# A change to a kernel

A Trainium2 kernel in raw Bass. Each change is traced through the code before it is run; then its result is given, and at the end why.

## The reference

~~~python
import numpy as np
import jax
import jax.numpy as jnp
def _softmax(x, axis=-1):
    return jax.nn.softmax(x, axis=axis)
def _gelu(x):
    return jax.nn.gelu(x, approximate=True)
def _silu(x):
    return jax.nn.silu(x)
def _sigmoid(x):
    return jax.nn.sigmoid(x)
def _layernorm(x, axis=-1, eps=1e-05):
    m = jnp.mean(x, axis=axis, keepdims=True)
    v = jnp.var(x, axis=axis, keepdims=True)
    return (x - m) / jnp.sqrt(v + eps)
def _scatter_add(tgt, idx, src, axis=0):
    return tgt.at[idx].add(src)
def _segment_sum(src, seg, n):
    return jax.ops.segment_sum(src, seg, n)
kernel_name = 'mk_gnn_ffn_d1_gnn_r8_0d09bc'
def setup_inputs(seed: int=0):
    np.random.seed(seed)
    _w = jnp.asarray
    def _rec_inputs():
        import jax
        import jax.numpy as jnp
        _gk = jax.random.key(seed)
        x = -0.000125 + 0.9999 * jax.random.normal(jax.random.fold_in(_gk, 1), (8192, 512), jnp.float32)
        src = jax.random.randint(jax.random.fold_in(_gk, 2), (131072,), 0, 8192, jnp.int32)
        dst = jax.random.randint(jax.random.fold_in(_gk, 3), (131072,), 0, 8192, jnp.int32)
        _o = jnp.argsort(dst, stable=True)
        src = src[_o]
        dst = dst[_o]
        edge_weight = jax.random.uniform(jax.random.fold_in(_gk, 12), (131072,), jnp.float32, 0.0, 0.999998)
        return (x, src, dst, edge_weight)
    x, src, dst, edge_weight = _rec_inputs()
    def _L0_gnn_setup():
        import jax, jax.numpy as jnp
        import numpy as np
        N_NODES = 8192
        N_EDGES = 65536
        FEAT_DIM = 512
        EMBED_DIM = 512
        key = jax.random.key(seed)
        k1, k2, k3, k4, k5 = jax.random.split(key, 5)
        x = jax.random.normal(k1, (N_NODES, FEAT_DIM), dtype=jnp.float32)
        limit = float(np.sqrt(6.0 / (EMBED_DIM + FEAT_DIM)))
        weight = jax.random.uniform(k2, (EMBED_DIM, FEAT_DIM), dtype=jnp.float32, minval=-limit, maxval=limit)
        row = jax.random.randint(k3, (N_EDGES,), 0, N_NODES, dtype=jnp.int64)
        col = jax.random.randint(k4, (N_EDGES,), 0, N_NODES, dtype=jnp.int64)
        vals = jax.random.uniform(k5, (N_EDGES,), dtype=jnp.float32)
        return {'x': x, 'weight': weight, 'row': row, 'col': col, 'vals': vals}
    _L0_gnn_all = _L0_gnn_setup()
    _L0_gnn_in = {k: v for k, v in _L0_gnn_all.items() if k in ('weight',)}
    del _L0_gnn_all
    def _L0_ffn_setup():
        import jax, jax.numpy as jnp
        import numpy as np
        MARK_AX = 0
        OP_MUL = 1
        OPCODE_BASE = 2
        ALU_LO, ALU_HI = (64, 80)
        AX_CARRY_LO, AX_CARRY_HI = (96, 112)
        OUTPUT_LO, OUTPUT_HI = (128, 144)
        NIB_A, NIB_B, RESULT, OP_START = (0, 1, 2, 3)
        GE_DIM = 160
        N_POS = 8
        N_LAYERS = 7
        OPCODE = 27
        def _decode_nibble(x16):
            return jnp.argmax(x16 > 0.5, axis=-1).astype(x16.dtype)
        key = jax.random.key(seed)
        k1, k2, k3 = jax.random.split(key, 3)
        x_bd = jax.random.uniform(k1, (4, 1024, 512), dtype=jnp.float32)
        W = jax.random.normal(k2, (N_LAYERS, GE_DIM, GE_DIM), dtype=jnp.float32) * 0.05
        b = jax.random.normal(k3, (N_LAYERS, GE_DIM), dtype=jnp.float32) * 0.01
        return {'x_bd': x_bd, 'W': W, 'b': b}
    _L0_ffn_all = _L0_ffn_setup()
    _L0_ffn_in = {k: v for k, v in _L0_ffn_all.items() if k in ('W', 'b')}
    del _L0_ffn_all
    return {'x': x, 'src': src, 'dst': dst, 'edge_weight': edge_weight, 'L0_gnn_weight': _L0_gnn_in['weight'], 'L0_ffn_W': _L0_ffn_in['W'], 'L0_ffn_b': _L0_ffn_in['b']}
def reference(x, src, dst, edge_weight, L0_gnn_weight, L0_ffn_W, L0_ffn_b):
    import jax
    import jax.numpy as jnp
    def _L0_gnn_ref(x, weight, row, col, vals):
        import jax, jax.numpy as jnp
        import numpy as np
        N_NODES = 8192
        N_EDGES = 65536
        FEAT_DIM = 512
        EMBED_DIM = 512
        h = jnp.einsum('nf,ef->ne', x, weight)
        msgs = vals[:, None] * h[col]
        out = jax.ops.segment_sum(msgs, row, num_segments=N_NODES)
        return out
    def _L0_ffn_ref(x_bd, W, b):
        import jax, jax.numpy as jnp
        import numpy as np
        MARK_AX = 0
        OP_MUL = 1
        OPCODE_BASE = 2
        ALU_LO, ALU_HI = (64, 80)
        AX_CARRY_LO, AX_CARRY_HI = (96, 112)
        OUTPUT_LO, OUTPUT_HI = (128, 144)
        NIB_A, NIB_B, RESULT, OP_START = (0, 1, 2, 3)
        GE_DIM = 160
        N_POS = 8
        N_LAYERS = 7
        OPCODE = 27
        def _decode_nibble(x16):
            return jnp.argmax(x16 > 0.5, axis=-1).astype(x16.dtype)
        B, S, D = x_bd.shape
        mask = (x_bd[..., MARK_AX] >= 0.5) & (x_bd[..., OP_MUL] >= 0.5)
        a_lo = _decode_nibble(x_bd[..., ALU_LO:ALU_LO + 16])
        a_hi = _decode_nibble(x_bd[..., ALU_HI:ALU_HI + 16])
        b_lo = _decode_nibble(x_bd[..., AX_CARRY_LO:AX_CARRY_LO + 16])
        b_hi = _decode_nibble(x_bd[..., AX_CARRY_HI:AX_CARRY_HI + 16])
        op_val = x_bd[..., OPCODE_BASE + OPCODE]
        x_ge = jnp.zeros((B, S, N_POS, GE_DIM), dtype=x_bd.dtype)
        x_ge = x_ge.at[..., 0, NIB_A].set(a_lo)
        x_ge = x_ge.at[..., 1, NIB_A].set(a_hi)
        x_ge = x_ge.at[..., 0, NIB_B].set(b_lo)
        x_ge = x_ge.at[..., 1, NIB_B].set(b_hi)
        x_ge = x_ge.at[..., :, OP_START + OPCODE].set(op_val[..., None])
        h = x_ge
        for i in range(N_LAYERS):
            h = jnp.einsum('bspd,ed->bspe', h, W[i]) + b[i]
            if i < N_LAYERS - 1:
                h = jax.nn.relu(h)
        res_lo = jnp.clip(jnp.round(h[..., 0, RESULT]), 0, 15).astype(jnp.int32)
        res_hi = jnp.clip(jnp.round(h[..., 1, RESULT]), 0, 15).astype(jnp.int32)
        m = mask[..., None].astype(x_bd.dtype)
        add_lo = 2.0 * jax.nn.one_hot(res_lo, 16, dtype=x_bd.dtype) * m
        add_hi = 2.0 * jax.nn.one_hot(res_hi, 16, dtype=x_bd.dtype) * m
        out = x_bd.at[..., OUTPUT_LO:OUTPUT_LO + 16].add(add_lo)
        out = out.at[..., OUTPUT_HI:OUTPUT_HI + 16].add(add_hi)
        return out
    x = x + _L0_gnn_ref(_layernorm(x, axis=-1), L0_gnn_weight, src, dst, edge_weight)
    x = x + _L0_ffn_ref(_layernorm(x, axis=-1)[None], L0_ffn_W, L0_ffn_b)[0]
    return x
_drawn_inputs = setup_inputs
def setup_inputs(seed=0):
    import zlib
    import numpy as np
    out = dict(_drawn_inputs(seed))
    spreads = {}
    factors = {}
    for name, (base, spread) in spreads.items():
        noise = np.random.default_rng([zlib.crc32(name.encode()), seed]).standard_normal(out[name].shape)
        drawn = base * np.exp(spread * noise) if base else spread * noise
        out[name] = jnp.asarray(drawn.astype(out[name].dtype))
    for name, factor in factors.items():
        out[name] = (out[name] * factor).astype(out[name].dtype)
    return out
~~~

## The kernel

This version passes the check below. Parts that the changes do not touch are left out, as marked.

~~~python
from contextlib import ExitStack
from itertools import chain, islice
import concourse.bass as bass
from concourse import mybir
F32 = mybir.dt.float32
I32 = mybir.dt.int32
I16 = mybir.dt.int16
BF16 = mybir.dt.bfloat16
ALU = mybir.AluOpType
ACT = mybir.ActivationFunctionType
AX_X = mybir.AxisListType.X
def gnn_ffn(nc, x, src, dst, edge_weight, gnn_w, ffn_w, ffn_b, out):
    P = 128
    N, D = x.shape
    E = src.shape[0]
    T = N // P
    KD = D // P
    PARTS = 4
    NC = E // (P * PARTS)
    NS = NC + T - 1
    NSP = NC + T
    AHEAD = 8
    MORE = 2 * AHEAD
# ... lines 24 to 36 stand in the diff
    GH = G // 2
    GP = 96
    LH = L - 2
    NT = 4
# ... lines 41 to 46 left out
    GS = 216
# ... lines 48 to 54 left out
    def sort_slots():
# ... lines 56 to 76 left out
        for what in ("maxima", "counts", "rows"):
            yield what + " summed", 0, 0
            for _ in range(TURN_SLOTS):
                yield "rest", 0, 0
            yield what, 0, 0
    TURNS = 2 * (QB - 7) - 1
# ... lines 83 to 92 stand in the diff
        for g in range(2):
            for at, (what, _, _) in enumerate(SORT_SLOTS):
                if g and vector > end - 12.0 and not is_open:
                    head = at
# ... lines 97 to 106 left out
                vector += vector_times.get(what, 0.0)
                inverts.append(0)
                while b < LOADS and (vector > start + (b * LT + 1) * tile or what in ON_TENSOR and b <= n // LT):
                    inverts[-1], b = inverts[-1] + 1, b + 1
        inverts[-1] += LOADS - b
# ... lines 112 to 125 stand in the diff
        def sb(name, shape, dt=F32):
            return ctx.enter_context(nc.sbuf_tensor(name, shape, dt))
        def sem(name):
            return ctx.enter_context(nc.semaphore(name))
        h_dram = nc.dram_tensor("h_rows", [N, D], F32, kind="Internal").ap()
        x1 = sb("x1", [P, T, D])
        EARLY = 2 * LH * 2 * GP + 4 * GP + 4 * 2 * GS
        AT_S = RING * D
        AT_EARLY = AT_S + SR * P
# ... lines 135 to 141 stand in the diff
            at = [start]
            def carve(n, dt=F32):
                at[0] += n
                assert at[0] <= end, (at[0], end)
                v = region[:, at[0] - n:at[0]]
                return v if dt == F32 else v.bitcast(dt)
            return carve
        carve = carver(0, AT_IOTA)
        w_load = carve(KD * D).rearrange("p (k f) -> p k f", k=KD)
# ... lines 151 to 156 left out
        carve = carver(AT_EARLY, AT_IOTA)
        all_fwT = carve(2 * LH * 2 * GP)[0:GP, :]
        fwT = all_fwT.rearrange("p (h l e) -> p h l e", h=2, l=LH)
        all_fw_in = carve(4 * GP)[0:GP, :]
# ... lines 161 to 163 left out
        iota_n = region[:, AT_IOTA:AT_DATA].bitcast(I16)
        carve = carver(AT_DATA, AT_SORT)
        dst_i = [carve(NC, I32) for _ in range(PARTS)]
        src_f = [carve(NC) for _ in range(PARTS)]
# ... lines 168 to 177 stand in the diff
        chunk_end = carve(NC).bitcast(I32)
        tile_end = carve(T).bitcast(I32)
        carve = carver(0, AT_EARLY)
# ... lines 181 to 200 left out
        carve = carver(AT_IOTA, AT_DATA)
        wide = max(SLOTS + P, PASSES * GS)
        both = carve(wide)
# ... lines 204 to 214 left out
        ident = sb("ident", [P, P])
        before = sb("before", [P, P])
# ... lines 217 to 225 left out
        w_sum = sb("w_sum", [P, 2 * KD])
# ... lines 227 to 235 left out
        bias = sb("bias", [GP, 2, L - 1])
        fw_out = sb("fw_out", [GP, 2])
        b_out = sb("b_out", [1, 1])
        psum = ctx.enter_context(nc.psum_tensor("psum", [P, 8 * D], F32))
        banks = psum[:, 0:AGG * D].rearrange("p (t f) -> p t f", t=AGG)
        def bank(i, n=1):
            return psum[:, i * D:(i + n) * D]
        XT_BANK, LOW_BANK, KEY_BANK, WEIGHT_BANK = 4, 4, 6, 7
        turned_keys = bank(KEY_BANK)[:, 0:NC]
        turned_weights = bank(WEIGHT_BANK)[:, 0:NC]
        counted = bank(WEIGHT_BANK)[:, NC:NC + T + 1]
        s_w = sem("w_loaded")
        s_edge = [[sem(f"{what}_loaded{g}") for what in ("src", "dst", "weight")] for g in range(PARTS)]
        s_x = [sem(f"x_loaded{i}") for i in range(LOADS)]
        s_const = sem("constants")
        s_v = sem("vector_steps")
        s_sort = [sem(f"sort_steps{g}") for g in range(PARTS)]
        s_turn_k = [sem(f"keys_turned_psum{g}") for g in range(PARTS)]
        s_turn_w = [sem(f"weights_turned_psum{g}") for g in range(PARTS)]
        s_key_in = [sem(f"keys_turned{g}") for g in range(PARTS)]
        s_wgt_in = [sem(f"weights_turned{g}") for g in range(PARTS)]
# ... lines 257 to 260 left out
        s_sum, s_wmean, s_wc = sem("row_sums"), sem("w_means"), sem("w_centred")
        s_wtr, s_wev = sem("w_transposed"), sem("w_evacuated")
# ... lines 263 to 265 left out
        s_hst = [sem(f"h_stored{u}") for u in range(4)]
# ... lines 267 to 275 left out
        s_fz = sem("ffn_in_cleared")
# ... lines 277 to 300 left out
        def counters(eng, *names):
            found = [ctx.enter_context(eng.register(name)) for name in names]
# ... lines 303 to 308 left out
        def ranges(g, i):
            first, last = max(0, i - NC + 1), min(T - 1, i)
            return ({"min_val": g * T + 1 + first, "max_val": g * T + 1 + last},
                    {"min_val": g * NC + 1 + i - last, "max_val": g * NC + 1 + i - first})
        def not_below_zero(eng, loaded, wanted):
            for of, to in zip(loaded, wanted):
# ... lines 315 to 321 stand in the diff
                if what == "turn":
                    if turns == turn:
                        break
                    turns += 1
# ... lines 326 to 340 left out
        def _(sp):
            def load_edges(g):
                for to, given, done_by in zip((src_f[g].bitcast(I32), dst_i[g], weight[g]), (src, dst, edge_weight), s_edge[g]):
                    sp.dma_start(to, given.rearrange("(g p t) -> g p t", g=PARTS, p=P)[g]).then_inc(done_by, 16)
            def load_x(i):
# ... lines 346 to 375 stand in the diff
            def landed(c):
                sp.wait_ge(s_gat[c % RING], 16 * (c // RING + 1))
                sp.sem_inc(s_landed, 1)
            def free(c):
                g, i = divmod(c, NC)
                if i == 0:
                    sp.wait_ge(s_tab, g + 1)
                if i % MORE == 0:
                    sp.reg_load(ends, chunk_end[row_of(g), i:i + MORE])
# ... lines 385 to 396 stand in the diff
                for k in range(h * (QT // NH), (h + 1) * (QT // NH)):
                    t = slice(k * NH, (k + 1) * NH)
                    sp.wait_ge(s_hot, k + 1)
                    sp.dma_start(out_v[:, t, 0:late], x1[:, t, 0:late]).then_inc(s_out, 16)
            for h in range(QUARTERS):
                t = slice(h * QT, (h + 1) * QT)
                sp.wait_ge(s_y, (h + 1) * QT)
                sp.dma_start(out_v[:, t, late:D], x1[:, t, late:D]).then_inc(s_out, 16)
# ... lines 405 to 407 left out
            sp.wait_ge(s_out, 16 * (QUARTERS + T // NH))
        @block.gpsimd
        def _(pool):
# ... lines 411 to 425 stand in the diff
            for c in range(CH):
                g, i = divmod(c, NC)
                if c >= RING:
                    pool.wait_ge(s_free, c - RING + 1)
# ... lines 430 to 434 left out
                ).then_inc(s_gat[c % RING], 16)
            for h in range(QUARTERS):
# ... lines 437 to 439 left out
                for n in range(h * QT, (h + 1) * QT):
                    pool.tensor_scalar(x1[:, n, :], x1[:, n, :], gain[:, n:n + 1], shift[:, n:n + 1],
                                       ALU.mult, ALU.add).then_inc(s_y, 1)
        @block.scalar
        def _(act):
            act.preload_act_table(ACT.Sqrt)
            act.wait_ge(s_w, 16)
            sums = [0]
            def row_sum(a, func, bias, into):
                if sums[0] > 1:
                    act.wait_ge(s_sum, sums[0] - 1)
                act.activation(junk[:, sums[0] % 2, :], a, func, bias=bias, accum_out=into).then_inc(s_sum, 1)
                sums[0] += 1
            for k in range(KD):
                row_sum(w_load[:, k, :], ACT.Copy, 0.0, w_sum[:, k:k + 1])
# ... lines 455 to 461 stand in the diff
                act.wait_ge(s_x[n // LT], 16)
                row_sum(x1[:, n, :], ACT.Copy, 0.0, x_sum[:, n:n + 1])
            def x_means(b):
# ... lines 465 to 474 left out
            def w_out(k):
                act.wait_ge(s_wtr, k + 1)
                act.activation(wT[:, k, :], bank(k), ACT.Copy).then_inc(s_wev, 1)
            def xT_out(n):
                act.wait_ge(s_tr, n + 1)
                if n >= 2:
                    act.wait_ge(s_mm, n - 1)
                act.activation(xT[:, n % 2, :, :].rearrange("p k n -> p (k n)"), bank(XT_BANK + n % 2), ACT.Copy
                               ).then_inc(s_tev, 1)
            def h_rows_out(n):
                act.wait_ge(s_mm, n + 1)
                if n % LT == 0:
                    act.wait_ge(s_rstd, n // LT + 1)
                if n >= 4:
                    act.wait_ge(s_hst[n % 4], 16 * (n // 4))
                act.activation(h_out[:, n % 4, :], bank(n % 4), ACT.Copy, scale=x_rstd[:, n:n + 1]).then_inc(s_hev, 1)
            turned_out = [0, 0]
            def turn_out(g):
                turn = turned_out[g]
                turned_out[g] += 1
                buffer = progress(turn)[1]
# ... lines 496 to 502 stand in the diff
                        turn_out(g)
            def statistics():
                for b in range(LOADS):
                    for n in range(b * LT, (b + 1) * LT):
# ... lines 507 to 514 left out
                    yield
            known = statistics()
            def some_statistics(units):
# ... lines 518 to 536 stand in the diff
                act.activation(bank((u + 1) % AGG), x1[:, u % T, :], ACT.Copy).then_inc(s_seed, 1)
            ends = counters(act, *[f"tile_end{k}" for k in range(AHEAD)])
            ended = counters(act, "tile_ended")
# ... lines 540 to 542 left out
            for u in range(PARTS * T):
# ... lines 544 to 549 left out
                act.wait_ge(s_const, 7)
                act.wait_ge(s_done, ended[0])
                if g < PARTS - 1:
                    act.activation(x1[:, n, :], bank((u + 1) % AGG), ACT.Copy).then_inc(s_agg, 1)
                else:
                    act.activation(x1[:, n, :], bank((u + 1) % AGG), ACT.Copy, accum_out=all_sum[:, n:n + 1]).then_inc(s_agg, 1)
                if u + AGG < PARTS * T:
                    seed(u + AGG)
                if g == PARTS - 1:
# ... lines 559 to 561 left out
                    act.activation(neg_mean[:, :], all_sum[:, n:n + 1], ACT.Copy, scale=-1.0 / D).then_inc(s_ev, 1)
# ... lines 563 to 569 left out
            for l in range(LH):
                for h in range(2):
                    last = act.activation(fwT[0:GH, h, l, :].rearrange("p (s e) -> p s e", s=2)[:, :, 0:GH],
# ... lines 573 to 576 left out
            base = [ctx.enter_context(act.register(f"abase{i}")) for i in range(NT)]
            layers, single = counters(act, "layers_wanted", "act_alone")
# ... lines 579 to 587 left out
            def layers_of_pass(between):
                for l in range(L - 1):
                    act.reg_add(layers, layers, 1)
                    for e in range(2):
                        act.wait_ge(s_fs[e], layers)
                        act.activation(act_f[:, l % 2, e, :], bank(2 * (l % 2) + e)[0:GP, 0:2 * GS], ACT.Relu,
                                       bias=bias[:, e, l:l + 1]).then_inc(s_fa[e], 1)
# ... lines 595 to 613 left out
        def _(dve):
            steps = [0]
            def step(ins):
# ... lines 617 to 620 left out
            dve.wait_ge(s_const, 2)
            dve.tensor_copy(part_f[:, :], part_i[:, :])
            step(dve.tensor_scalar(odd_i[:, :], part_i[:, :], 1, None, ALU.bitwise_and))
            step(dve.tensor_scalar(odd_sign[:, 1:2], odd_i[:, :], 2.0, -1.0, ALU.mult, ALU.add))
# ... lines 625 to 633 stand in the diff
                    if what == "pack":
                        dve.wait_ge(s_edge[g][0], 16)
                        dve.tensor_scalar(keys[1].bitcast(I32), src_f[g].bitcast(I32), KEY, 0x3C000000,
                                          ALU.logical_shift_left, ALU.bitwise_or).then_inc(s_sort[g], 1)
                        dve.wait_ge(s_edge[g][1], 16)
                        dve.wait_ge(s_sort[g], 1)
# ... lines 640 to 646 stand in the diff
                        if k == 1:
                            v = a.rearrange("p (b q) -> p b q", q=4)[:, :, 2:4]
                            dve.tensor_scalar(v, v, -1.0, None, ALU.mult).then_inc(s_sort[g], 1)
                        elif k < 7:
                            u = 1 << (k - 1)
                            v = a.rearrange("p (b q) -> p b q", q=4 * u)[:, :, u:3 * u]
                            dve.tensor_scalar(v, v, -1.0, None, ALU.mult).then_inc(s_sort[g], 1)
                        elif k == 7:
                            v = a.rearrange("p (b s q) -> p b s q", s=2, q=64)
                            dve.tensor_scalar(v[:, :, 0, :], v[:, :, 0, :], odd_sign[:, 0:1], None, ALU.mult)
                            dve.tensor_scalar(v[:, :, 1, :], v[:, :, 1, :], odd_sign[:, 1:2], None, ALU.mult
                                              ).then_inc(s_sort[g], 1)
                        else:
                            u = 1 << (k - 8)
                            v = a.rearrange("p (b q) -> p b q", q=min(4 * u, NC))[:, :, u:min(3 * u, NC)]
                            dve.tensor_scalar(v, v, -1.0, None, ALU.mult).then_inc(s_sort[g], 1)
# ... lines 663 to 700 stand in the diff
                                          ).then_inc(s_index, 1)
                    elif what == "source":
                        src_i = keys[1 - now].bitcast(I32)
                        step(dve.tensor_scalar(src_i, keys[now].bitcast(I32), KEY, N - 1,
# ... lines 705 to 716 left out
                    elif what == "counts":
                        dve.wait_ge(s_const, 7)
# ... lines 719 to 727 left out
                    elif what == "rows":
                        dve.wait_ge(s_stair[g], 3)
                        r = row_of(g)
                        for cols, summed in ((slice(0, NC), turned_keys[r, :]), (slice(NC, NSP), counted[r, 0:T])):
                            dve.tensor_scalar(tile_of[r, cols], summed, float(g * T + 1), None, ALU.add)
                        dve.scalar_tensor_tensor(chunk_end[r, :], turned_weights[r, :], float(g * NS + 1),
                                                 iota_n[r, 0:NC], ALU.add, ALU.add).then_inc(s_tab, 1)
# ... lines 735 to 746 stand in the diff
            minus_tile, of_step = counters(dve, "dve_minus_tile", "dve_chunk")
            def build(g, i):
                if i % MORE == 0:
                    dve.reg_load(walk, tile_of[row_of(g), i:i + MORE])
                of_tile, of_chunk = ranges(g, i)
                dve.reg_alu(minus_tile, walk[i % MORE], -1, ALU.mult)
                dve.reg_alu(of_step, minus_tile, g * T + 1 + g * NC + 1 + i, ALU.add)
                tile = dve.snap(walk[i % MORE], **of_tile)
                chunk = dve.snap(of_step, **of_chunk)
                slot = g * NS + i
                if slot >= SR:
                    dve.wait_ge(s_done, slot + 1 - SR)
                dve.scalar_tensor_tensor(spread[:, slot % SR, :], iota_n[:, bass.ds((tile - (g * T + 1)) * P, P)],
                                         src_f[g][:, bass.ds(chunk - (g * NC + 1), 1)],
# ... lines 761 to 777 stand in the diff
                dve.memset(cleared, 0.0)
            dve.memset(zero_row[:, :], 0.0)
            dve.memset(upto[:, :], 0.0).then_inc(s_rese, 1)
# ... lines 781 to 783 left out
            def done(ins):
# ... lines 785 to 791 left out
            dve.tensor_scalar(gain[:, :], all_rstd[:, :], 1.0, None, ALU.add).then_inc(s_gain, 1)
# ... lines 793 to 851 left out
            def add_hots(h):
                for half in range(QT // NH):
                    k = h * (QT // NH) + half
                    t = slice(k * NH, (k + 1) * NH)
                    for g in range(NH // NT):
                        dve.wait_ge(s_sp, k * (NH // NT) + g + 1)
                        for i in range(NT):
                            n = k * NH + g * NT + i
                            last = dve.scalar_tensor_tensor(junk_b[:, i * P:(i + 1) * P], iota_p[:, :], place[:, n:n + 1],
# ... lines 861 to 876 left out
                    dve.tensor_tensor(x1[:, t, OUT0:OUT0 + 32], x1[:, t, OUT0:OUT0 + 32],
                                      hot.rearrange("p t s j -> p t (s j)"), ALU.add).then_inc(s_hot, 1)
# ... lines 879 to 891 left out
                    find_features(h + 2)
                answers(h)
# ... lines 894 to 905 stand in the diff
                if n >= 2:
                    pe.wait_ge(s_tev, n - 1)
                for k in range(KD):
                    last = pe.transpose(bank(XT_BANK + n % 2)[:, k * P:(k + 1) * P], x1[:, n, k * P:(k + 1) * P], ident[:, :])
                last.then_inc(s_tr, 1)
            def multiply(n):
                pe.wait_ge(s_tev, n + 1)
                if n < 4:
                    pe.wait_ge(s_wev, KD)
                else:
                    pe.wait_ge(s_hev, n - 3)
                for k in range(KD):
                    last = pe.matmul(bank(n % 4), xT[:, n % 2, k, :], wT[:, k, :], start=(k == 0), stop=(k == KD - 1))
                last.then_inc(s_mm, 1)
# ... lines 920 to 935 stand in the diff
                pe.wait_ge(s_sort[g], steps)
                for b in range(NC // P):
                    last = pe.transpose(bank(KEY_BANK)[:, b * P:(b + 1) * P], keys[buffer][:, b * P:(b + 1) * P], ident[:, :])
                last.then_inc(s_stair[g], 1)
            def sum_counts(g):
# ... lines 941 to 945 left out
                for b in range(blocks):
                    last = pe.matmul(counted[0:T, T:T + 1], below[:, b * T:(b + 1) * T], ones[:, 0:1],
                                     start=(b == 0), stop=(b == blocks - 1))
                last.then_inc(s_stair[g], 1)
            def sum_rows(g):
                buffer = progress(TURNS)[1]
# ... lines 952 to 956 left out
            turned = [0] * PARTS
            def of_sort(g, what):
                if what == "turn":
                    turn_edges(g, turned[g])
                    turned[g] += 1
                elif what == "maxima summed":
                    turn_maxima(g)
                elif what == "counts summed":
                    sum_counts(g)
# ... lines 966 to 973 stand in the diff
                    if tile == n:
                        of_sort(g, what)
# ... lines 976 to 978 left out
            def add_step(g, i):
                if i == 0:
                    pe.wait_ge(s_tab, g + 1)
                if i % MORE == 0:
                    pe.reg_load(walk, tile_of[row_of(g), i:i + MORE])
                tile = walk[i % MORE]
                pe.reg_alu(minus_tile, tile, -1, ALU.mult)
                pe.reg_alu(chunk, minus_tile, g * T + 1 + g * NC + 1 + i, ALU.add)
                pe.reg_alu(chunk_wanted, chunk, 0, ALU.max)
                pe.reg_alu(tile_wanted, tile, 0, ALU.max)
                slot = g * NS + i
                pe.wait_ge(s_op, slot + 1)
                pe.wait_ge(s_landed, chunk_wanted)
                pe.wait_ge(s_seed, tile_wanted)
                pe.matmul(banks[:, bass.ds(pe.snap(tile_wanted) % AGG, 1), :].rearrange("p t f -> p (t f)"),
# ... lines 994 to 1005 stand in the diff
            pe.wait_ge(s_fw, 32)
            for l in range(LH):
                for d in range(2):
                    for e in range(2):
                        o = l * D + d * G + e * GH
                        last = pe.transpose(psum[0:GH, o:o + GH], fw_load[:, e, l, d * GH:(d + 1) * GH],
                                            ident[0:GH, 0:GH])
            last.then_inc(s_fwt, 1)
            pe.wait_ge(s_win, 16 * 12)
            pe.wait_ge(s_fb, 16 * 5)
            base = [ctx.enter_context(pe.register(f"pbase{i}")) for i in range(NT)]
            layers, pass_no, single = counters(pe, "layers_done", "passes_done", "pe_alone")
            def rank_quarter(h):
# ... lines 1019 to 1023 left out
                pe.matmul(bank(7)[:, QT:2 * QT], ones[:, :], marked[:, t], start=True, stop=True).then_inc(s_rank2, 1)
            def pack_tiles(h, g):
# ... lines 1026 to 1029 left out
                for i in range(NT):
                    last = pe.matmul(bank(5 + 2 * (g % 2))[0:5, i * P:(i + 1) * P], f_in[:, k * NT + i, :],
                                     slot_hot[:, g * NT + i, :], start=True, stop=True)
                last.then_inc(s_pk, 1)
            def spread_tiles(h, g):
# ... lines 1035 to 1037 left out
                for i in range(NT):
                    b = pe.snap(base[i], min_val=0, max_val=SLOTS)
                    last = pe.matmul(bank(6)[:, i * P:(i + 1) * P], ones_b[:, :], answer[:, bass.ds(b, P)],
                                     start=True, stop=True)
                last.then_inc(s_sp, 1)
            def one_pass(slots, between):
                for l in range(L - 1):
                    if l:
                        pe.reg_add(layers, layers, 1)
                    for e in range(2):
                        to = bank(2 * (l % 2) + e)[0:GP, 0:2 * GS]
                        rows = slice(e * GP, (e + 1) * GP)
                        if l == 0:
                            for s in range(2):
                                last = pe.matmul(to[:, s * GS:(s + 1) * GS], fw_in[:, s, rows], packed[:, slots],
                                                 start=True, stop=True)
                        else:
                            for d in range(2):
                                if e == 0:
                                    pe.wait_ge(s_fa[d], layers)
                                last = pe.matmul(to, fwT[:, d, l - 1, rows], act_f[:, (l - 1) % 2, d, :],
# ... lines 1059 to 1113 left out
~~~

## The check

Each version is built for the chip and then run in the instruction-level simulator with its race detector on. The run must end, and the outputs must be finite and agree with the reference within bounds. A version can fail by a data race, a semaphore race, a deadlock, NaN or inf, wrong values, a read of memory that it has not written, or a refusal by the build. The simulator fills memory that was never written with NaN and refuses most reads of bytes that still belong to an earlier tile. The race detector takes semaphore waits and drains, with what follows from them, as order. Queue order serves between TensorE's matmuls and transposes, except in the row-tile case below; on another engine it does not order a compute instruction's write after an earlier compute instruction's read, whatever the distance. It also counts as data races, when nothing orders them, two engines on one PSUM bank and 32-partition quadrant, reads included; two matmuls from different row tiles of one tiling mode into one bank and quadrant; and two Pool instructions in which different Q7 cores both read or both write the same 16 partitions, the cores being counted from each operand's start partition. A wait on an engine's compute instruction covers its earlier compute instructions. Most reads of SBUF or PSUM bytes last written under another tensor's name are refused, padding included.

## Change 1, to the kernel above

~~~diff
--- before.py
+++ after.py
@@ -24,13 +24,14 @@
     CH = PARTS * NC
     KEY = 13
     QB = (NC * P).bit_length() - 1
-    RING = 8
+    RING = 10
     SR = 8
     AGG = 4
     BEHIND = 2
     TURN_SLOTS = 6
     FFN_AT = 16
     LOADS = 16
+    FIRST_LOADS = 6
     LT = T // LOADS
     LAST_STEPS = 12
     L, G = ffn_w.shape[0], ffn_w.shape[1]
@@ -83,10 +84,11 @@
     SORT_SLOTS = list(sort_slots())
     ON_TENSOR = ("turn", "maxima summed", "counts summed", "rows summed")
     assert sum(what == "turn" for what, _, _ in SORT_SLOTS) == TURNS
+    assert sum(what == "weights" for what, _, _ in SORT_SLOTS) % 2 == 1
     def plan():
-        vector_times = {"pack": 6.0, "flip": 0.3, "keys": 0.6, "weights": 0.85, "turned": 1.9, "maxima": 2.5,
+        vector_times = {"pack": 6.0, "flip": 0.3, "keys": 0.65, "weights": 0.65, "turned": 1.9, "maxima": 2.5,
                         "counts": 2.0, "rows": 2.0, "index": 0.4, "source": 0.8}
-        turn, tile, start = 0.9, 3.75, 24.0
+        turn, tile, start = 0.9, 3.86, 15.5
         vector, tensor, n, behind, inverts, b = 3.0, start, 0, [], [], 0
         end = start + T * tile + turn * (TURNS + 3)
         head, is_open = 0, False
@@ -112,14 +114,18 @@
         return behind, inverts, head
     BEHIND_TILE, INVERTS, HEAD = plan()
     HEAD_TURNS = sum(what == "turn" for what, _, _ in SORT_SLOTS[:HEAD])
-    def slots_with_steps(g):
-        left = SORT_SLOTS[HEAD if g == 0 else 0:] if g + 1 < PARTS else []
-        share = {"keys": 1.0, "weights": 1.0, "turned": 1.2, "flip": 0.4, "rest": 0.5}
-        room = (NS - LAST_STEPS) / max(1.0, sum(share.get(what, 0.7) for what, _, _ in left))
-        found, at = [0] * NS, 0.0
-        for what, _, _ in left:
-            found[int(at * room)] += 1
-            at += share.get(what, 0.7)
+    def slots_with_steps():
+        left = [(g, slot) for g in range(1, PARTS) for slot in SORT_SLOTS[HEAD if g == 1 else 0:]]
+        def share(what):
+            return {"keys": 1.0, "weights": 0.9, "turned": 0.9, "flip": 0.4, "rest": 0.5}.get(what, 0.7)
+        shares = [share(what) for _, (what, _, _) in left]
+        room = ((PARTS - 1) * NS - LAST_STEPS) / sum(shares)
+        found, at = [0] * (PARTS * NS), 0.0
+        for (g, _), of_one in zip(left, shares):
+            step = int(at * room)
+            assert step < g * NS - LAST_STEPS
+            found[step] += 1
+            at += of_one
         return found
     ctx = ExitStack()
     with ctx:
@@ -135,7 +141,7 @@
         AT_IOTA = AT_EARLY + EARLY
         AT_DATA = AT_IOTA + N // 2
         AT_SORT = AT_DATA + PARTS * 3 * NC
-        AT_TAB = AT_SORT + 3 * NC + NC // 2
+        AT_TAB = AT_SORT + 4 * NC
         REGION = AT_TAB + NSP + NC + T
         region = sb("region", [P, REGION])
         def carver(start, end):
@@ -168,10 +174,10 @@
         weight = [carve(NC) for _ in range(PARTS)]
         carve = carver(AT_SORT, AT_TAB)
         keys = [carve(NC), carve(NC)]
-        rest = carve(NC + NC // 2)
+        rest = carve(2 * NC)
         swaps = [rest[:, i * NC // 2:(i + 1) * NC // 2].bitcast(I32) for i in range(2)]
-        low_kept = rest[:, NC:NC + NC // 2]
-        below = low_kept
+        other_weights = rest[:, NC:2 * NC]
+        below = other_weights[:, 0:NC // P * T]
         over = rest[0:T, 0:NSP]
         carve = carver(AT_TAB, REGION)
         tile_of = carve(NSP).bitcast(I32)
@@ -315,7 +321,10 @@
                 eng.reg_alu(to, of, 0, ALU.max)
         def row_of(g):
             return slice(32 * g, 32 * g + 1)
-        SORT_STEPS = {"pack": 2, "flip": 1, "keys": 3, "weights": 3}
+        SORT_STEPS = {"pack": 3, "flip": 1, "keys": 3, "weights": 2}
+        BY_SCALAR = (TURNS, HEAD_TURNS) + (0,) * (PARTS - 2)
+        def weights_of(g):
+            return other_weights, weight[g]
         def progress(turn):
             steps = turns = buffer = 0
             for what, _, _ in SORT_SLOTS:
@@ -346,30 +355,37 @@
                 n = T // LOADS
                 sp.dma_start(x1[:, i * n:(i + 1) * n, :],
                              x[i * n * P:(i + 1) * n * P, :].rearrange("(t p) f -> p t f", p=P)).then_inc(s_x[i], 16)
+            sp.dma_start(w_load, gnn_w.rearrange("(k p) f -> p k f", p=P)).then_inc(s_w, 16)
             load_edges(0)
-            sp.dma_start(w_load, gnn_w.rearrange("(k p) f -> p k f", p=P)).then_inc(s_w, 16)
-            for i in range(LOADS):
+            for i in range(FIRST_LOADS):
                 load_x(i)
-            for g in range(1, PARTS):
-                load_edges(g)
             for n in range(T):
                 sp.wait_ge(s_hev, n + 1)
                 sp.dma_start(h_dram[n * P:(n + 1) * P, :], h_out[:, n % 4, :]).then_inc(s_hst[n % 4], 16)
+                batch, left = divmod(n, LT)
+                if left == 0 and FIRST_LOADS + batch < LOADS:
+                    load_x(FIRST_LOADS + batch)
+                elif left == 0 and 0 < FIRST_LOADS + batch - LOADS + 1 < PARTS:
+                    load_edges(FIRST_LOADS + batch - LOADS + 1)
             def load_ffn():
                 sp.wait_ge(s_fz, 4)
                 for h in range(2):
                     sp.dma_start(fw_load[:, h, :, :], ffn_w[1:L - 1, h * GH:(h + 1) * GH, :].rearrange("l e d -> e l d")
                                  ).then_inc(s_fw, 16)
+                    yield
                 with nc.allow_non_contiguous_dma(reason="columns of the first layer, and the biases: a few hundred words"):
                     for r, s, c in ((0, 0, IN_A), (2, 0, IN_B), (4, 0, IN_OP), (1, 1, IN_A), (3, 1, IN_B), (4, 1, IN_OP)):
                         for h in range(2):
                             sp.dma_start(fw_in[r:r + 1, s, h * GP:h * GP + GH], ffn_w[0:1, h * GH:(h + 1) * GH, c]
                                          ).then_inc(s_win, 16)
+                            yield
                     for h in range(2):
                         e = slice(h * GH, (h + 1) * GH)
                         sp.dma_start(bias[0:GH, h, :], ffn_b[0:L - 1, e].rearrange("l e -> e l")).then_inc(s_fb, 16)
+                        yield
                         sp.dma_start(fw_out[0:GH, h:h + 1], ffn_w[L - 1, RESULT:RESULT + 1, e].rearrange("a e -> e a")
                                      ).then_inc(s_fb, 16)
+                        yield
                     sp.dma_start(b_out[:, :], ffn_b[L - 1:L, RESULT:RESULT + 1]).then_inc(s_fb, 16)
             ends = counters(sp, *[f"chunk_end{k}" for k in range(MORE)])
             ended = counters(sp, "chunk_ended")
@@ -385,12 +401,13 @@
                 not_below_zero(sp, ends[i % MORE:i % MORE + 1], ended)
                 sp.wait_ge(s_done, ended[0])
                 sp.sem_inc(s_free, 1)
+            ffn = load_ffn()
             for c in range(CH):
                 landed(c)
                 if c >= BEHIND:
                     free(c - BEHIND)
-                if c == FFN_AT:
-                    load_ffn()
+                if c >= FFN_AT and c % 2 == 0:
+                    next(ffn, None)
             out_v = out.rearrange("(t p) f -> p t f", p=P)
             late = OUT0 + 32
             def store_hots(h):
@@ -411,15 +428,15 @@
             pool.iota(iota_p[:, :], [[1, P]], base=0, channel_multiplier=0,
                       allow_small_or_imprecise_dtypes=True).then_inc(s_const, 1)
             pool.iota(part_i[:, :], [[0, 1]], base=0, channel_multiplier=1).then_inc(s_const, 1)
+            pool.iota(iota_n, [[1, N]], base=0, channel_multiplier=0,
+                      allow_small_or_imprecise_dtypes=True).then_inc(s_const, 1)
             pool.memset(ones[:, :], 1.0).then_inc(s_const, 1)
-            pool.wait_ge(s_const, 3)
+            pool.wait_ge(s_const, 4)
             pool.affine_select(out=ident[:, :], in_=ones[:, :], compare_op=ALU.is_equal, fill=0.0, base=0,
                                pattern=[[1, P]], channel_multiplier=-1).then_inc(s_const, 1)
             pool.affine_select(out=before[:, :], in_=ones[:, :], compare_op=ALU.is_gt, fill=0.0, base=0,
                                pattern=[[1, P]], channel_multiplier=-1).then_inc(s_const, 1)
             pool.iota(rev[:, :], [[0, 4], [-1, 16]], base=16, channel_multiplier=0,
-                      allow_small_or_imprecise_dtypes=True).then_inc(s_const, 1)
-            pool.iota(iota_n, [[1, N]], base=0, channel_multiplier=0,
                       allow_small_or_imprecise_dtypes=True).then_inc(s_const, 1)
             for u in range(4):
                 pool.wait_ge(s_hst[u], 16 * (T // 4))
@@ -455,7 +472,7 @@
             act.wait_ge(s_sum, sums[0])
             act.activation(w_sum[:, KD:2 * KD], w_sum[:, 0:KD], ACT.Copy, scale=-1.0 / D).then_inc(s_wmean, 1)
             act.wait_ge(s_wmean, 1)
-            for k in range(KD):
+            for k in range(KD // 2):
                 act.activation(w_load[:, k, :], w_load[:, k, :], ACT.Identity, bias=w_sum[:, KD + k:KD + k + 1]
                                ).then_inc(s_wc, 1)
             def x_sums(n):
@@ -496,7 +513,7 @@
                 act.wait_ge(s_turn_k[g], turn + 1)
                 act.activation(keys[buffer], turned_keys, ACT.Copy).then_inc(s_key_in[g], 1)
                 act.wait_ge(s_turn_w[g], turn + 1)
-                act.activation(weight[g], turned_weights, ACT.Copy).then_inc(s_wgt_in[g], 1)
+                act.activation(weights_of(g)[buffer], turned_weights, ACT.Copy).then_inc(s_wgt_in[g], 1)
             def turns_out(n):
                 for tile, g, what in BEHIND_TILE:
                     if tile == n and what == "turn":
@@ -518,19 +535,25 @@
                 for _ in range(units):
                     next(known, None)
             act.wait_ge(s_v, 1)
+            xT_out(0)
             for k in range(KD):
                 w_out(k)
+            xT_out(1)
             some_statistics(LT)
-            xT_out(0)
+            xT_out(2)
             some_statistics(LT + 2)
+            xT_out(3)
             for n in range(T):
-                if n:
+                if n > 3:
                     xT_out(n)
-                    h_rows_out(n - 1)
-                    turns_out(n - 1)
-                some_statistics(3)
-            h_rows_out(T - 1)
-            turns_out(T - 1)
+                if n > 1:
+                    h_rows_out(n - 2)
+                    turns_out(n - 2)
+                if n > 2:
+                    some_statistics(4 if n == 3 else 3)
+            for n in range(T - 2, T):
+                h_rows_out(n)
+                turns_out(n)
             def seed(u):
                 if u >= AGG:
                     act.wait_ge(s_agg, u - AGG + 1)
@@ -625,9 +648,12 @@
             step(dve.tensor_scalar(odd_sign[:, 0:1], odd_sign[:, 1:2], -1.0, None, ALU.mult))
             def sort_edges(g):
                 done = turns = now = half = 0
+                weights = weights_of(g)
+                keys_now, weights_now = keys[0], weights[0]
+                def both(a, j):
+                    return a.rearrange("p (b s d) -> p b s d", s=2, d=1 << (j if j < 7 else j - 7))
                 def pairs(a, j):
-                    v = a.rearrange("p (b s d) -> p b s d", s=2, d=1 << (j if j < 7 else j - 7))
-                    return v[:, :, 0, :], v[:, :, 1, :]
+                    return both(a, j)[:, :, 0, :], both(a, j)[:, :, 1, :]
                 def single(a, j):
                     return a.rearrange("p (b d) -> p b d", d=1 << (j if j < 7 else j - 7))
                 for what, k, j in SORT_SLOTS:
@@ -640,7 +666,8 @@
                         dve.tensor_tensor(keys[0].bitcast(I32), keys[1].bitcast(I32), dst_i[g], ALU.bitwise_or
                                           ).then_inc(s_sort[g], 1)
                         dve.wait_ge(s_edge[g][2], 16)
-                        done += 2
+                        dve.tensor_copy(weights_now, weight[g]).then_inc(s_sort[g], 1)
+                        done += 3
                     elif what == "flip":
                         a = keys[now]
                         dve.wait_ge(s_sort[g], done)
@@ -663,38 +690,40 @@
                         done += 1
                         dve.wait_ge(s_sort[g], done)
                     elif what == "keys":
-                        low, high = pairs(keys[now], j)
+                        low, high = pairs(keys_now, j)
                         to_low, to_high = pairs(keys[1 - now], j)
-                        low_w, high_w = pairs(weight[g], j)
                         swap = single(swaps[half], j)
-                        kept = single(low_kept, j)
                         dve.wait_ge(s_sort[g], done - 1)
                         dve.tensor_tensor(swap, low, high, ALU.is_gt).then_inc(s_sort[g], 1)
-                        if turns:
+                        if turns > BY_SCALAR[g]:
+                            dve.wait_ge(s_turn_w[g], turns)
+                        elif turns:
                             dve.wait_ge(s_wgt_in[g], turns)
                         dve.wait_ge(s_sort[g], done)
-                        dve.tensor_copy(kept, low_w).then_inc(s_sort[g], 1)
+                        dve.tensor_copy(weights[1 - now], weights_now).then_inc(s_sort[g], 1)
                         dve.wait_ge(s_sort[g], done + 1)
                         dve.tensor_tensor(to_low, low, high, ALU.min).then_inc(s_sort[g], 1)
                         done += 3
                     elif what == "weights":
                         dve.wait_ge(s_sort[g], done - 1)
-                        dve.copy_predicated(low_w, swap, high_w).then_inc(s_sort[g], 1)
+                        dve.tensor_tensor(to_high, low, high, ALU.max).then_inc(s_sort[g], 1)
                         dve.wait_ge(s_sort[g], done)
-                        dve.tensor_tensor(to_high, low, high, ALU.max).then_inc(s_sort[g], 1)
-                        dve.wait_ge(s_sort[g], done + 1)
-                        dve.copy_predicated(high_w, swap, kept).then_inc(s_sort[g], 1)
-                        done += 3
+                        dve.copy_predicated(both(weights[1 - now], j),
+                                            swap.unsqueeze(2).to_broadcast(both(weights_now, j).shape),
+                                            both(weights_now, j)[:, :, ::-1, :]).then_inc(s_sort[g], 1)
+                        done += 2
                         now = 1 - now
                         half = 1 - half
+                        keys_now, weights_now = keys[now], weights[now]
                     elif what == "turned":
                         turns += 1
-                        if turns > (TURNS, HEAD_TURNS, 0, 0)[g]:
+                        if turns <= BY_SCALAR[g]:
+                            dve.wait_ge(s_key_in[g], turns)
+                        else:
+                            weights_now = turned_weights
                             dve.wait_ge(s_turn_k[g], turns)
-                            dve.tensor_copy(keys[now], turned_keys).then_inc(s_key_in[g], 1)
-                            dve.wait_ge(s_turn_w[g], turns)
-                            dve.tensor_copy(weight[g], turned_weights).then_inc(s_wgt_in[g], 1)
-                        dve.wait_ge(s_key_in[g], turns)
+                            dve.tensor_copy(keys_now, turned_keys).then_inc(s_key_in[g], 1)
+                            dve.wait_ge(s_key_in[g], turns)
                     elif what == "index":
                         dve.wait_ge(s_sort[g], done)
                         dve.tensor_scalar(dst_i[g], keys[now].bitcast(I32), N - 1, None, ALU.bitwise_and
@@ -735,12 +764,19 @@
                         dve.wait_ge(s_tab, g + 1)
                     yield what
             inverted = [0]
+            centred = [False]
             def invert(b):
                 dve.wait_ge(s_sd, b + 1)
                 dve.reciprocal(x_rstd[:, b * LT:(b + 1) * LT], x_sd[:, b * LT:(b + 1) * LT]).then_inc(s_rstd, 1)
                 inverted[0] += 1
             second = sort_edges(1)
             for what, ready in zip(chain(sort_edges(0), islice(second, HEAD)), INVERTS):
+                if not centred[0]:
+                    dve.wait_ge(s_wmean, 1)
+                    for k in range(KD // 2, KD):
+                        dve.tensor_scalar(w_load[:, k, :], w_load[:, k, :], w_sum[:, KD + k:KD + k + 1], None, ALU.add
+                                          ).then_inc(s_wc, 1)
+                    centred[0] = True
                 for _ in range(ready):
                     invert(inverted[0])
             walk = counters(dve, *[f"dve_tile{k}" for k in range(MORE)])
@@ -761,17 +797,16 @@
                                          weight[g][:, bass.ds(chunk - (g * NC + 1), 1)].to_broadcast([P, P]),
                                          ALU.is_equal, ALU.mult).then_inc(s_op, 1)
             dve.wait_ge(s_mm, T)
-            for g in range(PARTS):
-                following = second if g == 0 else sort_edges(g + 1)
-                for i, slots in enumerate(slots_with_steps(g)):
-                    build(g, i)
-                    for _ in range(slots):
-                        next(following)
-                    if g == 0 and i == SR:
-                        for u in range(4):
-                            dve.wait_ge(s_hst[u], 16 * (T // 4))
-                        for cleared in (all_fwT, all_fw_in, bias.rearrange("p h l -> p (h l)"), fw_out[:, :]):
-                            dve.memset(cleared, 0.0).then_inc(s_fz, 1)
+            for u in range(4):
+                dve.wait_ge(s_hst[u], 16 * (T // 4))
+            following = chain(second, *[sort_edges(g) for g in range(2, PARTS)])
+            for at, slots in enumerate(slots_with_steps()):
+                build(*divmod(at, NS))
+                for _ in range(slots):
+                    next(following)
+                if at == SR:
+                    for cleared in (all_fwT, all_fw_in, bias.rearrange("p h l -> p (h l)"), fw_out[:, :]):
+                        dve.memset(cleared, 0.0).then_inc(s_fz, 1)
             go, = counters(dve, "dve_live")
             dve.wait_ge(s_ev, 2 * T)
             for cleared in (packed, answer):
@@ -894,12 +929,13 @@
             add_hots(QUARTERS - 1)
         @block.tensor
         def _(pe):
-            pe.wait_ge(s_const, 4)
-            pe.wait_ge(s_wc, KD)
-            for k in range(KD):
-                for j in range(KD):
-                    last = pe.transpose(bank(k)[:, j * P:(j + 1) * P], w_load[:, j, k * P:(k + 1) * P], ident[:, :])
-                last.then_inc(s_wtr, 1)
+            pe.wait_ge(s_const, 5)
+            def turn_w():
+                pe.wait_ge(s_wc, KD)
+                for k in range(KD):
+                    for j in range(KD):
+                        last = pe.transpose(bank(k)[:, j * P:(j + 1) * P], w_load[:, j, k * P:(k + 1) * P], ident[:, :])
+                    last.then_inc(s_wtr, 1)
             def turn_x(n):
                 if n % LT == 0:
                     pe.wait_ge(s_x[n // LT], 16)
@@ -920,16 +956,17 @@
             def turn_edges(g, turn):
                 steps, buffer = progress(turn)
                 pe.wait_ge(s_sort[g], steps - 1)
-                if turn or g:
-                    pe.wait_ge(s_key_in[g if turn else g - 1], turn if turn else TURNS)
+                if 0 < turn <= BY_SCALAR[g]:
+                    pe.wait_ge(s_key_in[g], turn)
                 for b in range(NC // P):
                     last = pe.transpose(bank(KEY_BANK)[:, b * P:(b + 1) * P], keys[buffer][:, b * P:(b + 1) * P], ident[:, :])
                 last.then_inc(s_turn_k[g], 1)
                 pe.wait_ge(s_sort[g], steps)
-                if turn or g:
-                    pe.wait_ge(s_wgt_in[g if turn else g - 1], turn if turn else TURNS)
+                if 0 < turn <= BY_SCALAR[g]:
+                    pe.wait_ge(s_wgt_in[g], turn)
                 for b in range(NC // P):
-                    last = pe.transpose(bank(WEIGHT_BANK)[:, b * P:(b + 1) * P], weight[g][:, b * P:(b + 1) * P], ident[:, :])
+                    last = pe.transpose(bank(WEIGHT_BANK)[:, b * P:(b + 1) * P],
+                                        weights_of(g)[buffer][:, b * P:(b + 1) * P], ident[:, :])
                 last.then_inc(s_turn_w[g], 1)
             def turn_maxima(g):
                 steps, buffer = progress(TURNS)
@@ -966,8 +1003,10 @@
                 elif what == "rows summed":
                     sum_rows(g)
             turn_x(0)
+            turn_x(1)
+            turn_w()
             for n in range(T):
-                if n + 1 < T:
+                if 0 < n < T - 1:
                     turn_x(n + 1)
                 multiply(n)
                 for tile, g, what in BEHIND_TILE:
@@ -994,12 +1033,12 @@
                           spread[:, slot % SR, :],
                           gathered[:, bass.ds(pe.snap(chunk_wanted) % RING, 1), :].rearrange("p s f -> p (s f)"),
                           start=False, stop=True, skip_group_check=True).then_inc(s_done, 1)
-            for g in range(PARTS):
-                following = islice(SORT_SLOTS, HEAD if g == 0 else 0, None)
-                for i, slots in enumerate(slots_with_steps(g)):
-                    add_step(g, i)
-                    for what, _, _ in islice(following, slots):
-                        of_sort(g + 1, what)
+            following = chain.from_iterable(((g, what) for what, _, _ in SORT_SLOTS[HEAD if g == 1 else 0:])
+                                            for g in range(1, PARTS))
+            for at, slots in enumerate(slots_with_steps()):
+                add_step(*divmod(at, NS))
+                for of_part, what in islice(following, slots):
+                    of_sort(of_part, what)
             assert turned == [TURNS] * PARTS
             go, = counters(pe, "pe_live")
             pe.wait_ge(s_x1, 1)
~~~

### Trace

1. Hunks in order.
- `RING` 8→10, `FIRST_LOADS = 6`.
- An odd-count assert and new `plan` times.
- `slots_with_steps` spans all parts.
- `AT_TAB` +128 words; `rest` is `2 * NC`, and `other_weights` and `below` are recarved.
- `SORT_STEPS`, `BY_SCALAR`, `weights_of`.
- SP: `w_load` goes first, x and edge loads are staggered, `load_ffn` is a generator.
- Pool: `iota_n` moves up, so `s_const` is renumbered.
- ACT: half of the centring, `weights_of(g)[buffer]` as target, h rows two tiles behind.
- DVE: ping-pong weights, PSUM weights read directly, the other half of the centring, one chained sort, earlier `s_hst` waits.
- PE: `turn_w` after two `turn_x`, fewer turn waits, a chained sort.

2. Sizes: T=64, KD=4, NC=256, NS=319, NSP=320, LT=4, QB=15, TURNS=15. Fifteen turns fit a bitonic sort whose last stage stops after j=7. That gives 120-7=113 exchanges, which is odd. The new assert then holds, and the last weights land in `weights[1]`, which is `weight[g]`, as `build` expects.

3. Exchange with `done`=D. `is_gt` waits D-1, the previous `max`, and posts D+1. The weight copy waits D, the previous predicated copy, and posts D+2. `min` waits D+1 and posts D+3. `max` waits D+2 and posts D+4. The predicated copy waits D+3 and posts D+5, so swap and copied weights are complete. The next `is_gt` waits D+4, so both key halves are complete. `pack` posts 3, matching `done += 3` and `SORT_STEPS`. Values: low takes high where swap is set, and the `::-1` view does the reverse for high. `max` and `min` write disjoint halves. This closes.

4. After a turn, could PE overwrite bank 7 while DVE still reads it? In DVE-handled turns, the copy and the predicated copy read `turned_weights` after `s_turn_w`. The next `turn_edges` waits for `s_sort` at `steps - 1` and `steps`, and those increments follow the readers. For ACT-handled turns the `0 < turn <= BY_SCALAR[g]` waits remain. Turn 0 of a later part follows `rows`, which waits `s_stair[g]` 3 and precedes that part's `pack` on DVE. Only one VectorE input lies in PSUM, within the limit in the Trainium skill's PSUM page.

5. `other_weights` holds the new pack copy. Can PE still be reading `below` or `over` there? `s_stair[g]` at 3 is waited before the next part's pack. The overlap of `over` (rest 0:320) with `below` (rest 256:384) has the same columns as before.

6. Early aliases: with ring 10, `spread` starts at 5120 and may overlie `h_out` where it lay elsewhere before. The carve lines are left out. The `s_hst` waits for every store now stand before the first `build`. Each store follows `h_rows_out`, so both ACT work and PE reads are behind them. Pool waits for the same stores before gathers.

7. Tile pipeline. PE: turn_x(0), turn_x(1), turn_w, multiply(0); then turn_x(2), multiply(1). ACT: xT_out(0), four `w_out`, xT_out(1), xT_out(2) needing `s_mm` 1, xT_out(3) needing 2. multiply(0) needs `s_tev` 1 and `s_wev` 4, both available. multiply(4) needs `s_hev` 1, produced at ACT n=2. In the middle, xT_out(n) needs multiply(n-2), whose `s_hev` n-5 has passed. Last, h rows 62 and 63 follow the loop. No cycle.

8. Does ACT block on `s_rstd` before issuing its own statistics? The units per batch are partly left out; LT then LT+2 suggest ten. At n=2, ten units are issued, so batch 0 is done. At n=6, 10+4+3+3=20, exactly two batches. At n=10 there are 32, against 30. In total 194 cover 160. This fits.

9. `turns_out(m)` now follows `xT_out(m + 2)`, which needs PE to finish every sort item at tile m. Two turns in one tile up to T - 3 would deadlock. Between two turns lies vector time (turned 1.9 plus an exchange), so a plan that advances tiles would likely separate them. The advance itself is left out. A turn at m+1 comes after turn_x(m+2), which is safe.

10. Staggered loads: x batch 6 follows `s_hev` 1, and batch 15 follows tile 36, while its statistics start near ACT loop 48. Edges 1 follow tile 40, needing eleven inverts. Part 0's vector time is about 3+6+147+4+28+8=196, and the invert for batch 10 comes after 15.5+41·3.86=174. So DVE has issued it before blocking on part 1's pack. FFN: 18 yields over hundreds of even chunks; `s_fz` comes from build 8. All loads complete.

11. Centring: ACT does k=0,1, DVE does k=2,3 after `s_wmean`, which covers the ACT reads. The only printed wait, `KD`, is met by all four increments together. Constants: ones is number 4, `ident` 5, `iota_n` 3, total 7; the waits of 4, 5 and 7 agree.

12. Chained sorts: the share formula must finish part 1 before step 307. Were the head 0.4 of a part, the end would be about 0.6/2.6·945=218. Part 2's sort then overlaps part 0's builds, but `src_f[g]`, `weight[g]` and the table rows at 32g are separate. `s_tab` still rises in part order. DVE and PE consume identical lists.

13. Space: region = 6144+4032+4096+3072+1024+640 = 19008 words, 76032 bytes; `x1` is 131072. The sum is 207104 of about 212,800, leaving about 5,700 bytes for the small tensors. Four [P, P] tensors take at most about 2048, and the six vectors of 256 bytes 1.5 KB. Several declarations are left out, so the total stays near the limit but unproven. `% RING` with 10 is also no longer a power of two; the Trainium skill does not say how it lowers.

14. The riskiest new access is the direct PSUM weight read across a turn. It closes through `pe.wait_ge(s_sort[g], steps)`. Remaining doubts are build matters: space, modulo 10, and the reversed view. No printed line yields a fault, so a pass is forecast.

Verdict before the run: it passes the check (chance of passing: 72 in 100).

### Result

The version passed the check. It also gave the right result on a Trainium2 chip.

## Why change 1 passed

A near version gave wrong values:

~~~text
output 0 (8192, 512): relative error 4.565e-01 (under 2e-2 is asked for); farthest at (6093, 81): -0.43210476636886597 for 33.9732551574707
~~~

From that version to this one:

~~~diff
--- before.py
+++ after.py
@@ -85,4 +85,5 @@
     ON_TENSOR = ("turn", "maxima summed", "counts summed", "rows summed")
     assert sum(what == "turn" for what, _, _ in SORT_SLOTS) == TURNS
+    assert sum(what == "weights" for what, _, _ in SORT_SLOTS) % 2 == 1
     def plan():
         vector_times = {"pack": 6.0, "flip": 0.3, "keys": 0.65, "weights": 0.65, "turned": 1.9, "maxima": 2.5,
@@ -321,8 +322,8 @@
         def row_of(g):
             return slice(32 * g, 32 * g + 1)
-        SORT_STEPS = {"pack": 2, "flip": 1, "keys": 3, "weights": 2}
+        SORT_STEPS = {"pack": 3, "flip": 1, "keys": 3, "weights": 2}
         BY_SCALAR = (TURNS, HEAD_TURNS) + (0,) * (PARTS - 2)
         def weights_of(g):
-            return weight[g], other_weights
+            return other_weights, weight[g]
         def progress(turn):
             steps = turns = buffer = 0
@@ -666,5 +667,6 @@
                                           ).then_inc(s_sort[g], 1)
                         dve.wait_ge(s_edge[g][2], 16)
-                        done += 2
+                        dve.tensor_copy(weights_now, weight[g]).then_inc(s_sort[g], 1)
+                        done += 3
                     elif what == "flip":
                         a = keys[now]
~~~

The easiest place to break is which buffer holds the weights when a part's sort ends. Each "weights" slot writes `weights[1 - now]` and flips `now`. The count of such slots is odd, which the new assert checks and the build accepted, so the last exchange writes index 1. `build` reads `weight[g]`, so index 1 must be `weight[g]`: `return other_weights, weight[g]` does that. Since the sort then starts from index 0, `dve.tensor_copy(weights_now, weight[g])` seeds it, with `SORT_STEPS` and `done` raised to 3 for the added increment.

The near version had `return weight[g], other_weights`. It ended with the sorted weights in `other_weights`, while `weight[g]` kept the state before the last exchange. The sources, taken from `keys[now]`, had been through that exchange. Every pair it swapped therefore met the other edge's weight. That yields finite, wrong sums, as the message's relative error of 4.565e-01 shows, and no race. The message names no buffer, but these lines are the whole difference. The rule comes from the code: the parity of the exchanges picks the final buffer, and the reader is fixed to one name.

The trace in hindsight. The forecast was right. Step 2 decided it: 120-7=113 exchanges, odd, so the result lands in `weight[g]`. Step 3 closed the seed copy by matching 3 increments with `done += 3`. Step 14 ranked the PSUM read as riskiest, though the near version broke on buffer parity.

Recounted: 19008 words, 76032 bytes, about 5,700 left; 194 units; 18 yields; step 307.

Steps 2, 6, 8, 9 and 13 leaned on left-out lines; the head share of 0.4 in step 12 and the ten units per batch in step 8 were guesses. The pass settles that the space, modulo 10 and the reversed view build, and that the pipeline and staggered loads end.

To carry over. When an in-place update becomes a two-buffer one, count the flips to the last write, check that the buffer there is the one its fixed-name reader uses, and check that the starting buffer is filled.
